# A change to a kernel

A Trainium2 kernel in raw Bass. Each change is traced through the code before it is run; then its result is given, and at the end why.

## The inputs

From the reference program:

~~~python
kernel_name = 'mk_rec_standalone_d1_rec_r8_55eb64'
_drawn_inputs = setup_inputs
def setup_inputs(seed: int=0):
    np.random.seed(seed)
    _w = jnp.asarray
    def _rec_inputs():
        import jax
        import jax.numpy as jnp
        _rk = jax.random.key(seed)
        r_x = -0.000849101 + 1.0004 * jax.random.normal(jax.random.fold_in(_rk, 1), (512, 39, 16), jnp.float32)
        return r_x
    r_x = _rec_inputs()
    def _L0_rec_setup():
        import jax, jax.numpy as jnp
        import numpy as np
        LAYER_SIZES = [128, 128, 128]
        F0 = 39
        D = 16
        B = 256
        key = jax.random.key(seed)
        ks = jax.random.split(key, 4)
        field_nums = [F0, LAYER_SIZES[0] // 2, LAYER_SIZES[1] // 2]
        x = jax.random.normal(ks[0], (B, F0, D), dtype=jnp.float32)
        W0 = jax.random.normal(ks[1], (F0 * field_nums[0], LAYER_SIZES[0]), dtype=jnp.float32) * 0.05
        W1 = jax.random.normal(ks[2], (F0 * field_nums[1], LAYER_SIZES[1]), dtype=jnp.float32) * 0.05
        W2 = jax.random.normal(ks[3], (F0 * field_nums[2], LAYER_SIZES[2]), dtype=jnp.float32) * 0.05
        b0 = jnp.zeros((LAYER_SIZES[0],), jnp.float32)
        b1 = jnp.zeros((LAYER_SIZES[1],), jnp.float32)
        b2 = jnp.zeros((LAYER_SIZES[2],), jnp.float32)
        return {'x': x, 'W0': W0, 'W1': W1, 'W2': W2, 'b0': b0, 'b1': b1, 'b2': b2}
    _L0_rec_all = _L0_rec_setup()
    _L0_rec_in = {k: v for k, v in _L0_rec_all.items() if k in ('W0', 'W1', 'W2', 'b0', 'b1', 'b2')}
    del _L0_rec_all
    return {'r_x': r_x, 'L0_rec_W0': _L0_rec_in['W0'], 'L0_rec_W1': _L0_rec_in['W1'], 'L0_rec_W2': _L0_rec_in['W2'], 'L0_rec_b0': _L0_rec_in['b0'], 'L0_rec_b1': _L0_rec_in['b1'], 'L0_rec_b2': _L0_rec_in['b2']}
def setup_inputs(seed=0):
    import zlib
    import numpy as np
    out = dict(_drawn_inputs(seed))
    spreads = {'L0_rec_b0': (0.0, 0.308), 'L0_rec_b1': (0.0, 0.481), 'L0_rec_b2': (0.0, 0.486)}
    factors = {}
    for name, (base, spread) in spreads.items():
        noise = np.random.default_rng([zlib.crc32(name.encode()), seed]).standard_normal(out[name].shape)
        drawn = base * np.exp(spread * noise) if base else spread * noise
        out[name] = jnp.asarray(drawn.astype(out[name].dtype))
    for name, factor in factors.items():
        out[name] = (out[name] * factor).astype(out[name].dtype)
    return out
~~~

## The kernel

This version passes the check below.

~~~python
from contextlib import ExitStack
import concourse.bass as bass
from concourse import mybir
F32 = mybir.dt.float32
F32R = mybir.dt.float32r
ALU = mybir.AluOpType
ACT = mybir.ActivationFunctionType
AX_X = mybir.AxisListType.X
FIELDS = 39
DIM = 16
BATCH = 512
SIZE = 128
HALF = SIZE // 2
COLS = BATCH * DIM
N = 512
BLOCKS = COLS // N
PAIRS = BLOCKS // 2
LOOP = 4
assert LOOP % 2 == 0 and (BLOCKS - 4) % LOOP == 0
BB = N // DIM
T0 = -(-FIELDS * (FIELDS - 1) // 2 // 128) + 1
LOW_WEIGHTS = 64
SQUARE_FIELD = [*range(FIELDS), *range(LOW_WEIGHTS - FIELDS), *range(FIELDS), *range(LOW_WEIGHTS - FIELDS, FIELDS)]
T12 = -(-FIELDS // 2)
G = 2
TILES = (T0, T12, T12)
KINDS = ("VPWS", "PWPWPPVPPV", "PPWPVPPWPV")
G12 = len(KINDS[1])
SCHEDULE = "111112100122221001212222"
ORDER_0 = "11W 13W 10W 12V 16P 14W 15P 17W 18P 19V 00W 01P 02W 03S"
ORDER_1 = ("22W 27W 20W 21W 10P 11W 23P 12P 13W 24V 14P 25P 00V 01P 02W 15P 03S 16V 17P 18P 19V 26P "
           "28P 29V")
XREP_AT_0, SQUARE_AT_0, SQUARE_LOW_AT_0 = 9, 10, 12
XREP_AT_1, SQUARE_AT_1, SQUARE_LOW_AT_1 = 9, 10, 14
RELU0_AT_1 = 4
SPLIT2_AT_1 = 0
UNDER1_AT, UNDER2_AT = (0, 8), (1, 6)
WHOLE_RING, RAW_RING, HI_RING, LO_RING = 4, 4, 6, 4
V_LAG = 2
WARM = 12
BETWEEN = 10
XREP_AT = 5
SQUARE_AT = 9
SQUARE_LOW_AT = 12
RELU0_AT = 21
RELU1_AT = 0
RELU2_AT = 3
SUM1_AT = 7
SUM2_AT = 8
assert KINDS[1][-1] == KINDS[2][-1] == "V"
def steps(schedule):
    seen, full = [0, 0, 0], []
    for c in schedule:
        layer = int(c)
        full.append((layer, seen[layer], KINDS[layer][seen[layer]]))
        seen[layer] += 1
    assert seen == [len(k) for k in KINDS]
    return full
STEP = steps(SCHEDULE)
BEGIN = {-1: [(0, g, "W") for g in range(len(KINDS[0]))],
         0: [(int(e[0]), int(e[1]), e[2]) for e in ORDER_0.split()],
         1: [(int(e[0]), int(e[1]), e[2]) for e in ORDER_1.split()]}
def order(j):
    if isinstance(j, int):
        return [e for e in BEGIN.get(j, STEP) if 0 <= j + (1, 0, -1)[e[0]] < BLOCKS]
    return STEP
def before(kinds, j, pos):
    here = sum(e[2] in kinds for e in order(j)[:pos])
    if isinstance(j, int):
        return here + sum(e[2] in kinds for i in range(-1, j) for e in order(i))
    return before(kinds, 3, 0) + (j - 3) * sum(e[2] in kinds for e in STEP) + here
def at(j, name):
    return {"xrep": {0: XREP_AT_0, 1: XREP_AT_1}, "square": {0: SQUARE_AT_0, 1: SQUARE_AT_1},
            "square_low": {0: SQUARE_LOW_AT_0, 1: SQUARE_LOW_AT_1}}[name].get(
                j if isinstance(j, int) else 3, {"xrep": XREP_AT, "square": SQUARE_AT, "square_low": SQUARE_LOW_AT}[name])
def first_of(j, layer):
    return next(g for l, g, _ in order(j) if l == layer)
def tiles_of(layer, g):
    return range(G * g, min(G * g + G, TILES[layer]))
def rows_of(layer, t):
    if layer == 0:
        return 128 if t < T0 - 1 else len(SQUARE_FIELD)
    return 128
def row_fields():
    fields = [f for f in range(FIELDS) for _ in range(3)]
    return fields + list(range(128 - len(fields)))
def pair_places():
    fields = row_fields()
    room = [[(p, t) for t in range(T0 - 1) for p in range(128) if fields[p] == f] for f in range(FIELDS)]
    held = [[] for _ in range(FIELDS)]
    def put(pair, tried):
        for f in pair:
            if f not in tried:
                tried.add(f)
                if len(held[f]) < len(room[f]):
                    held[f].append(pair)
                    return True
                for other in list(held[f]):
                    if put(other, tried):
                        held[f].remove(other)
                        held[f].append(pair)
                        return True
        return False
    for a in range(FIELDS):
        for b in range(a + 1, FIELDS):
            assert put((a, b), set())
    return [(p, t, f, pair[0] + pair[1] - f) for f in range(FIELDS) for (p, t), pair in zip(room[f], held[f])]
def weight_places():
    place, n = {}, {"split": 0, "whole": 0}
    for layer, g, kind in sorted(STEP):
        for t in tiles_of(layer, g):
            if kind != "W":
                place[layer, t] = n["split"]
                n["split"] += 1
            elif layer:
                place[layer, t] = n["whole"]
                n["whole"] += 1
            else:
                place[layer, t] = t
    return place, n["split"], n["whole"]
PLACE, N_SPLIT, N_WHOLE = weight_places()
SPLIT_TILES = [[t for l, g, k in sorted(STEP) if l == layer and k != "W" for t in tiles_of(l, g)]
               for layer in range(3)]
SPLIT_FROM = [PLACE[layer, ts[0]] for layer, ts in enumerate(SPLIT_TILES)]
SPLIT_COUNT = [len(ts) for ts in SPLIT_TILES]
SPLIT0 = [(PLACE[0, tiles_of(0, g)[0]], tiles_of(0, g)) for g, k in enumerate(KINDS[0]) if k != "W"]
WHOLE_FROM = [None] + [min(PLACE[layer, t] for g, k in enumerate(KINDS[layer]) if k == "W" for t in tiles_of(layer, g))
                       for layer in (1, 2)]
FOLD = (range(0, G), range(G, 2 * G), range(2 * G, T0))
assert sorted(e[:2] for e in BEGIN[1]) == sorted(e[:2] for e in STEP)
assert sorted(e[:2] for e in BEGIN[0]) == sorted(e[:2] for e in STEP if e[0] < 2)
assert len(SPLIT0) > 0 and SPLIT_COUNT[1] <= 16 and SPLIT_COUNT[2] <= 16
def cin(nc, x, x0, w0a, w0b, w0c, w1, w2, w1_whole, w2_whole, b, out):
    with ExitStack() as ctx:
        def sb(name, shape, dt=F32):
            return ctx.enter_context(nc.sbuf_tensor(name, shape, dt))
        def psum(name, shape):
            return ctx.enter_context(nc.psum_tensor(name, shape, F32))
        def sem(name):
            return ctx.enter_context(nc.semaphore(name))
        w0_tail = sb("w0_tail", [128, T0 - 2 * G, SIZE])
        w_whole = sb("w_whole", [128, N_WHOLE, SIZE])
        w_hi = sb("w_hi", [128, N_SPLIT, SIZE], F32R)
        w_lo = sb("w_lo", [128, N_SPLIT, SIZE], F32R)
        bias = sb("bias", [128, 3])
        xfirst = sb("xfirst", [128, 1 + T0, N])
        xshift = xfirst[:, 1:1 + T0, :]
        xwide = sb("xwide", [128, 2, T12, N])
        z_whole = sb("z_whole", [128, WHOLE_RING, G, N])
        z_raw = sb("z_raw", [128, RAW_RING, G, N])
        z_hi = sb("z_hi", [128, HI_RING, G, N], F32R)
        z_lo = sb("z_lo", [128, LO_RING, G, N], F32R)
        squares = sb("squares", [128, N], F32R)
        direct = sb("direct", [128, 2, N])
        last = sb("last", [128, N])
        sums01 = sb("sums01", [128, BATCH])
        sums2 = sb("sums2", [128, BATCH])
        acc = [psum(f"acc{l}", [128, N]) for l in range(3)]
        h = [psum("h0", [128, N]), psum("h1", [128, N])]
        xrep_psum = psum("xrep_psum", [128, N])
        z_psum = psum("z_psum", [128, G, N])
        stage = [None, xwide[:, 1, T12 - 4:T12, :].rearrange("p a (b s) -> p (a b) s", s=SIZE),
                 xwide[:, 1, T12 - 8:T12 - 4, :].rearrange("p a (b s) -> p (a b) s", s=SIZE)]
        w0_head = sums2[:].rearrange("p (t s) -> p t s", s=SIZE)
        zeros = z_hi[:, HI_RING - 1, 0, :]
        w0_parts = z_raw[:].rearrange("p a g n -> p (a g n)")
        w0_part = [w0_parts[:, 2 * ts[0] * SIZE:2 * (ts[-1] + 1) * SIZE].rearrange("p (e t s) -> p e t s", e=2, s=SIZE)
                   for ts in FOLD]
        w0_in = [sem(f"w0_in{k}") for k in range(len(FOLD))]
        w0_folded = sem("w0_folded")
        w_staged = [None, sem("w1_staged"), sem("w2_staged")]
        w_whole_in = [None, sem("w1_whole_in"), sem("w2_whole_in")]
        w_hi_made = sem("w_hi_made")
        w_lo_made = sem("w_lo_made")
        w0_third_made = sem("w0_third_made")
        w1_lo_made = sem("w1_lo_made")
        w2_lo_made = sem("w2_lo_made")
        bias_in = sem("bias_in")
        xfirst_in = sem("xfirst_in")
        xlast_in = sem("xlast_in")
        xfirst_head_in = [sem("xfirst_head_in0"), sem("xfirst_head_in1")]
        xw_in = [[sem(f"xw_in{p}_{g}") for g in range(G12)] for p in range(2)]
        made = {k: sem(f"z_made_{k}") for k in "WPV"}
        hi_made = sem("hi_made")
        lo_made = {"P": sem("lo_made_P"), "V": sem("lo_made_V")}
        square_x_in = sem("square_x_in")
        square_made = sem("square_made")
        square_lo_made = sem("square_lo_made")
        square_used = sem("square_used")
        whole_used = sem("whole_used")
        split_used = sem("split_used")
        xrep_ready = sem("xrep_ready")
        h_ready = [sem("h0_ready"), sem("h1_ready")]
        acc_read = [sem(f"acc_read{l}") for l in range(3)]
        summed = sem("summed")
        zero_set = sem("zero_set")
        zeros_made = sem("zeros_made")
        out_sent = sem("out_sent")
        def step_of(pair, par):
            return 2 * pair + 1 + par
        def slot(kinds, pair, par, pos, ring):
            j = step_of(pair, par)
            return before(kinds, j if isinstance(j, int) else 3 + par, pos) % ring
        for kinds, ring in (("W", WHOLE_RING), ("P", RAW_RING), ("PV", HI_RING), ("PV", LO_RING)):
            assert LOOP * sum(e[2] in kinds for e in STEP) % ring == 0
        def w0_of(ts):
            first, tensor = (0, w0_head) if ts[-1] < 2 * G else (2 * G, w0_tail)
            return tensor[:, ts[0] - first:ts[-1] + 1 - first, :]
        def has_squares(j):
            return not isinstance(j, int) or (0, len(KINDS[0]) - 1, "S") in order(j)
        def place_of(j, layer):
            return [e[:2] for e in order(j)].index((layer, len(KINDS[layer]) - 1))
        def made_all(j, layer):
            at = max(i for i, e in enumerate(order(j)) if e[0] == layer and e[2] != "S")
            kind = order(j)[at][2]
            return made[kind], before(kind, j, at) + 1
        def ready(eng, semaphore, value):
            if not isinstance(value, int) or value > 0:
                eng.wait_ge(semaphore, value)
        def take(eng, z, hi, lo, layer, g):
            n = len(tiles_of(layer, g))
            return eng.tensor_tensor(lo[:, 0:n, :], z[:, 0:n, :], hi[:, 0:n, :].bitcast(F32), ALU.subtract)
        block = ctx.enter_context(nc.Block())
        @block.sync
        def _(sp):
            def load_first(j, landed, slots=range(1 + T0), tile=xfirst):
                src = bass.AP(x0.tensor, x0.offset + 128 * (1 + T0) * N * j + N * slots[0],
                              [[(1 + T0) * N, 128], [1, len(slots) * N]])
                sp.dma_start(tile[:, slots[0]:slots[-1] + 1, :], src).then_inc(landed, 16)
            def load_wide(j, half, g):
                src = bass.AP(x.tensor, x.offset + 128 * T12 * N * j + 128 * G * N * g, [[G * N, 128], [1, G * N]])
                sp.dma_start(xwide[:, half, G * g:G * (g + 1), :], src).then_inc(xw_in[half][g], 16)
            def refill(pair, par):
                j = step_of(pair, par)
                for pos, (layer, g, kind) in enumerate(order(j)):
                    if layer == 0 and g == len(KINDS[0]) - 1 and not (isinstance(j, int) and j + 2 >= BLOCKS):
                        sp.wait_ge(*made_all(j, 0))
                        load_first(j + 2, xfirst_in, range(0, T0))
                        if kind == "S":
                            sp.wait_ge(square_lo_made, before("S", j, pos) + 1)
                        load_first(j + 2, square_x_in, range(T0, 1 + T0))
                    if layer == 2 and not (isinstance(j, int) and j + 1 >= BLOCKS):
                        sp.wait_ge(made[kind], before(kind, j, pos) + 1)
                        load_wide(j + 1, par, g)
            load_first(0, xfirst_head_in[0], range(0, 1 + G))
            sp.dma_start(w0_part[0], w0a).then_inc(w0_in[0], 16)
            sp.dma_start(w0_part[1], w0b).then_inc(w0_in[1], 16)
            load_first(0, xfirst_head_in[1], range(1 + G, 1 + 2 * G))
            sp.dma_start(w0_part[2], w0c).then_inc(w0_in[2], 16)
            sp.dma_start(bias[:], b).then_inc(bias_in, 16)
            load_first(0, xfirst_in, range(1 + 2 * G, T0))
            load_first(0, xlast_in, range(T0, 1 + T0))
            wide = [g for layer, g, _ in order(0) if layer == 1]
            load_wide(0, 0, wide[0])
            sp.dma_start(w_whole[:, 0:WHOLE_FROM[2], :], w1_whole).then_inc(w_whole_in[1], 16)
            load_wide(0, 0, wide[1])
            sp.dma_start(stage[1][:, 0:SPLIT_COUNT[1], :], w1).then_inc(w_staged[1], 16)
            for g in wide[2:]:
                load_wide(0, 0, g)
            sp.wait_ge(*made_all(-1, 0))
            load_first(1, xfirst_head_in[0], range(0, 1 + G))
            load_first(1, xfirst_head_in[1], range(1 + G, 1 + 2 * G))
            load_first(1, xfirst_in, range(1 + 2 * G, T0))
            load_first(1, square_x_in, range(T0, 1 + T0))
            sp.dma_start(stage[2][:, 0:SPLIT_COUNT[2], :], w2).then_inc(w_staged[2], 16)
            sp.dma_start(w_whole[:, WHOLE_FROM[2]:N_WHOLE, :], w2_whole).then_inc(w_whole_in[2], 16)
            for g in range(G12 - 4):
                load_wide(1, 1, g)
            sp.wait_ge(*made_all(0, 0))
            load_first(2, xfirst_in, range(0, T0))
            sp.wait_ge(w1_lo_made, 2)
            sp.wait_ge(whole_used, before("W", 0, 8))
            for g in range(G12 - 2, G12):
                load_wide(1, 1, g)
            sp.wait_ge(square_lo_made, 1)
            load_first(2, square_x_in, range(T0, 1 + T0))
            sp.wait_ge(w2_lo_made, 2)
            sp.wait_ge(whole_used, before("W", 1, 4))
            for g in range(G12 - 4, G12 - 2):
                load_wide(1, 1, g)
            for par in range(2):
                refill(0, par)
            with sp.Fori(1, PAIRS - 2) as pair:
                for par in range(2):
                    refill(pair, par)
            for par in range(2):
                refill(PAIRS - 2, par)
            done = BATCH - BB
            sp.wait_ge(summed, 2 * BLOCKS - 1)
            sp.dma_start(out[0:HALF, :], sums01[HALF:SIZE, :]).then_inc(out_sent, 16)
            sp.dma_start(out[HALF:SIZE, :], sums01[0:HALF, :]).then_inc(out_sent, 16)
            sp.dma_start(out[SIZE:2 * SIZE, 0:done], sums2[:, 0:done]).then_inc(out_sent, 16)
            sp.wait_ge(summed, 2 * BLOCKS + 1)
            sp.dma_start(out[SIZE:2 * SIZE, done:BATCH], sums2[:, done:BATCH]).then_inc(out_sent, 16)
            sp.wait_ge(out_sent, 64)
        @block.vector
        def _(dve):
            def products(pair, par, pos):
                j = step_of(pair, par)
                layer, g, kind = order(j)[pos]
                if kind == "S":
                    return
                n = len(tiles_of(layer, g))
                rows = rows_of(layer, G * g)
                if layer == 0:
                    if isinstance(j, int) and j == -1:
                        if g < len(xfirst_head_in):
                            dve.wait_ge(xfirst_head_in[g], 16)
                        elif g == len(xfirst_head_in):
                            dve.wait_ge(xfirst_in, 16)
                        else:
                            dve.wait_ge(xlast_in, 16)
                    elif isinstance(j, int) and j == 0:
                        if g == 0:
                            dve.wait_ge(xrep_ready, 1)
                        if g < len(xfirst_head_in):
                            dve.wait_ge(xfirst_head_in[g], 32)
                        else:
                            dve.wait_ge(xfirst_in, 32)
                    elif g == 0:
                        dve.wait_ge(xrep_ready, j + 1)
                        dve.wait_ge(xfirst_in, 16 * (j + 2))
                    if isinstance(j, int) and j < 0:
                        in0 = xfirst[0:rows, 0:1, :].to_broadcast([rows, n, N])
                    else:
                        in0 = xrep_psum[0:rows, None, :].to_broadcast([rows, n, N])
                    in1 = xshift[0:rows, G * g:G * g + n, :]
                    if g == len(KINDS[0]) - 1:
                        in0 = in1
                elif layer == 1:
                    if g == first_of(j, 1):
                        dve.wait_ge(h_ready[0], 2 * (j + 1))
                    dve.wait_ge(xw_in[1 - par % 2][g], 16 * (pair + par // 2 + par % 2 + 1))
                    in0 = h[0][:, None, :].to_broadcast([128, n, N])
                    in1 = xwide[:, 1 - par % 2, G * g:G * g + n, :]
                else:
                    if g == first_of(j, 2):
                        dve.wait_ge(h_ready[1], 2 * j)
                    in0 = h[1][:, None, :].to_broadcast([128, n, N])
                    in1 = xwide[:, par % 2, G * g:G * g + n, :]
                number = before(kind, j, pos)
                if kind == "W":
                    ready(dve, whole_used, number - WHOLE_RING + 1)
                    dst = z_whole[0:rows, slot("W", pair, par, pos, WHOLE_RING), 0:n, :]
                elif kind == "P":
                    ready(dve, lo_made["P"], number - RAW_RING + 1)
                    dst = z_raw[0:rows, slot("P", pair, par, pos, RAW_RING), 0:n, :]
                else:
                    ready(dve, lo_made["V"], number)
                    dst = z_psum[0:rows, 0:n, :]
                nc.vector.tensor_tensor(dst, in0, in1, ALU.mult).then_inc(made[kind], 1)
            def subtract(pair, par, pos):
                j = step_of(pair, par)
                layer, g, _ = order(j)[pos]
                number = before("PV", j, pos)
                dve.wait_ge(hi_made, number + 1)
                ready(dve, split_used, number - LO_RING + 1)
                take(nc.vector, z_psum,
                     z_hi[:, slot("PV", pair, par, pos, HI_RING)],
                     z_lo[:, slot("PV", pair, par, pos, LO_RING)], layer, g).then_inc(lo_made["V"], 1)
            def sum_direct(j, half):
                dve.wait_ge(acc_read[1], j + 1)
                nc.vector.tensor_reduce(sums01[:, bass.ds(BB * j, BB)],
                                        direct[:, half, :].rearrange("p (b d) -> p b d", d=DIM),
                                        AX_X, ALU.add).then_inc(summed, 1)
            def sum_last(j):
                dve.wait_ge(acc_read[2], j + 1)
                nc.vector.tensor_reduce(sums2[:, bass.ds(BB * j, BB)],
                                        last[:].rearrange("p (b d) -> p b d", d=DIM),
                                        AX_X, ALU.add).then_inc(summed, 1)
            def sum_last_half(k):
                dve.wait_ge(acc_read[2], BLOCKS + k)
                first = BB * (BLOCKS - 1) + BB // 2 * k
                nc.vector.tensor_reduce(sums2[:, first:first + BB // 2],
                                        last[:, N // 2 * k:N // 2 * (k + 1)].rearrange("p (b d) -> p b d", d=DIM),
                                        AX_X, ALU.add).then_inc(summed, 1)
            def step(pair, par):
                j = step_of(pair, par)
                late = []
                if (not isinstance(j, int) or j > 1) and order(j - 1)[-1][2] == "V":
                    late.append((V_LAG - 1, *((pair, par - 1) if par else (pair - LOOP // 2, LOOP - 1)), len(order(j - 1)) - 1))
                for pos, (layer, g, kind) in enumerate(order(j)):
                    while late and (kind == "V" or pos > late[0][0]):
                        subtract(*late.pop(0)[1:])
                    if isinstance(j, int) and (j, pos) == UNDER1_AT:
                        split_under(1, w1_lo_made, len(SPLIT0) + 1)
                    if isinstance(j, int) and (j, pos) == UNDER2_AT:
                        split_under(2, w2_lo_made, len(SPLIT0) + 2)
                    if pos == SUM1_AT and not (isinstance(j, int) and j < 1):
                        sum_direct(j - 1, par % 2)
                    if pos == SUM2_AT and not (isinstance(j, int) and j < 2):
                        sum_last(j - 2)
                    products(pair, par, pos)
                    if kind == "V":
                        late.append((pos + (1 if isinstance(j, int) and j == 0 else V_LAG), pair, par, pos))
                kept = order(j)[-1][2] == "V" and not (isinstance(j, int) and j == 0)
                for p in late[:-1] if kept else late:
                    subtract(*p[1:])
            def split_under(layer, made_low, hi_count):
                under, n = slice(HALF, 128), SPLIT_COUNT[layer] - 1
                dve.wait_ge(w_hi_made, hi_count)
                nc.vector.tensor_tensor(w_hi[under, SPLIT_FROM[layer] + n, :], stage[layer][under, n, :],
                                        w_hi[under, SPLIT_FROM[layer] + n, :].bitcast(F32),
                                        ALU.subtract).then_inc(made_low, 1)
            def fold(k):
                ts = FOLD[k]
                dve.wait_ge(w0_in[k], 16)
                nc.vector.tensor_tensor(w0_of(ts), w0_part[k][:, 0], w0_part[k][:, 1], ALU.add).then_inc(w0_folded, 1)
            zero = z_whole[:, WHOLE_RING - 1, 0, :]
            nc.vector.memset(zero, 0.0).then_inc(zero_set, 1)
            dve.wait_ge(zero_set, 1)
            nc.vector.tensor_copy(zeros, zero).then_inc(zeros_made, 1)
            dve.wait_ge(zeros_made, 1)
            products(-1, 0, 0)
            fold(0)
            fold(1)
            products(-1, 0, 1)
            fold(2)
            for pos in range(2, len(order(-1))):
                products(-1, 0, pos)
            a, third = SPLIT0[-1][0], slice(LOW_WEIGHTS, LOW_WEIGHTS + FIELDS)
            dve.wait_ge(w_hi_made, len(SPLIT0))
            nc.vector.tensor_tensor(w_hi[third, a, :], w0_of([T0 - 1])[third, 0, :], w_hi[third, a, :].bitcast(F32),
                                    ALU.subtract).then_inc(w0_third_made, 1)
            step(-1, 1)
            for par in range(2):
                step(0, par)
            with dve.Fori(0, (BLOCKS - 4) // LOOP) as turn:
                for par in range(LOOP):
                    step(LOOP // 2 * turn + 1, par)
            for par in range(2):
                step(PAIRS - 1, par)
            subtract(PAIRS - 1, 1, len(order(BLOCKS)) - 1)
            for k in range(2):
                sum_last_half(k)
        @block.gpsimd
        def _(pool):
            def subtract(pair, par, pos):
                j = step_of(pair, par)
                layer, g, _ = order(j)[pos]
                number = before("PV", j, pos)
                if has_squares(j) and not any(e[2] == "P" for e in order(j)[at(j, "square_low"):pos]) and pos >= at(j, "square_low"):
                    pool.wait_ge(square_lo_made, before("S", j, place_of(j, 0)) + 1)
                pool.wait_ge(hi_made, number + 1)
                ready(pool, split_used, number - LO_RING + 1)
                take(nc.gpsimd, z_raw[:, slot("P", pair, par, pos, RAW_RING)],
                     z_hi[:, slot("PV", pair, par, pos, HI_RING)],
                     z_lo[:, slot("PV", pair, par, pos, LO_RING)], layer, g).then_inc(lo_made["P"], 1)
            def square_low(j):
                n = before("S", j, place_of(j, 0))
                pool.wait_ge(lo_made["P"], before("P", j, at(j, "square_low")))
                pool.wait_ge(square_made, 2 * n + 2)
                nc.gpsimd.tensor_tensor(squares[0:FIELDS, :], xshift[0:FIELDS, T0 - 1, :],
                                        squares[0:FIELDS, :].bitcast(F32), ALU.subtract).then_inc(square_lo_made, 1)
            def step(pair, par):
                j = step_of(pair, par)
                for pos, (layer, g, kind) in enumerate(order(j)):
                    if isinstance(j, int) and j == 1 and pos == SPLIT2_AT_1:
                        split_layer(2, len(SPLIT0) + 2).then_inc(w2_lo_made, 1)
                    if pos == at(j, "square_low") and has_squares(j):
                        square_low(j)
                    if kind == "P":
                        subtract(pair, par, pos)
            def split(raw, a, n, rows, hi_count):
                pool.wait_ge(w_hi_made, hi_count)
                return nc.gpsimd.tensor_tensor(w_lo[0:rows, a:a + n, :], raw, w_hi[0:rows, a:a + n, :].bitcast(F32),
                                               ALU.subtract)
            def split_layer(layer, hi_count):
                n = SPLIT_COUNT[layer] - 1
                return split(stage[layer][:, 0:n, :], SPLIT_FROM[layer], n, 128, hi_count)
            for i, (a, ts) in enumerate(SPLIT0[:-1]):
                split(w0_of(ts), a, len(ts), 128, i + 1).then_inc(w_lo_made, 1)
            split_layer(1, len(SPLIT0) + 1).then_inc(w1_lo_made, 1)
            step(-1, 1)
            for par in range(2):
                step(0, par)
            with pool.Fori(0, (BLOCKS - 4) // LOOP) as turn:
                for par in range(LOOP):
                    step(LOOP // 2 * turn + 1, par)
            for par in range(2):
                step(PAIRS - 1, par)
        @block.tensor
        def _(pe):
            def contract(pair, par, pos):
                j = step_of(pair, par)
                layer, g, kind = order(j)[pos]
                ts = tiles_of(layer, g)
                last_g = g == len(KINDS[layer]) - 1
                first_g = g == first_of(j, layer)
                bank = 0 if isinstance(j, int) and (layer, j) == (2, BLOCKS) else layer
                dst = acc[bank][:, :]
                number = before(kind, j, pos)
                def matmul(w, z, t, first, final):
                    rows = rows_of(layer, t)
                    if w is None:
                        weights = w0_of([t])[0:rows, 0, :]
                    else:
                        weights = w[0:rows, PLACE[layer, t] - (SPLIT_FROM[layer] if w is stage[layer] else 0), :]
                    return nc.tensor.matmul(dst, weights, z[0:rows, t - G * g, :],
                                            start=first and first_g and t == G * g,
                                            stop=final and t == TILES[layer] - 1)
                stacked = ts[-1] if layer and last_g else None
                if first_g:
                    if isinstance(j, int) and (layer, j) == (2, BLOCKS):
                        pe.wait_ge(acc_read[0], BLOCKS)
                    else:
                        ready(pe, acc_read[layer], j + (1, 0, -1)[layer])
                if kind == "W":
                    pe.wait_ge(made["W"], number + 1)
                    z = z_whole[:, slot("W", pair, par, pos, WHOLE_RING)]
                    w = None if layer == 0 else w_whole
                    if layer and isinstance(j, int) and j == layer - 1 and g == first_of(j, layer):
                        pe.wait_ge(w_whole_in[layer], 16)
                    if layer and KINDS[layer][g] != "W":
                        pe.wait_ge(w_staged[layer], 16)
                        w = stage[layer]
                    for t in ts:
                        mm = matmul(w, z, t, True, True)
                    mm.then_inc(whole_used, 1)
                    return
                if isinstance(j, int) and layer == 0 and j in (0, 1):
                    pe.wait_ge(w_lo_made, len(SPLIT0) - 1)
                    pe.wait_ge(w0_third_made, 1)
                if isinstance(j, int) and (layer, j) == (1, 0):
                    pe.wait_ge(w1_lo_made, 2)
                if isinstance(j, int) and (layer, j) == (2, 1):
                    pe.wait_ge(w2_lo_made, 2)
                if kind == "S":
                    pe.wait_ge(square_lo_made, number + 1)
                    matmul(w_hi, squares[:, None, :], ts[0], True, True).then_inc(square_used, 1)
                    return
                pe.wait_ge(hi_made, before("PV", j, pos) + 1)
                hi = z_hi[:, slot("PV", pair, par, pos, HI_RING)]
                for t in ts:
                    matmul(w_hi, hi, t, True, False)
                for t in ts:
                    if t != stacked:
                        matmul(w_lo, hi, t, False, False)
                pe.wait_ge(lo_made[kind], number + 1)
                lo = z_lo[:, slot("PV", pair, par, pos, LO_RING)]
                for t in ts:
                    mm = matmul(w_hi, lo, t, False, True)
                mm.then_inc(split_used, 1)
            def step(pair, par):
                for pos in range(len(order(step_of(pair, par)))):
                    contract(pair, par, pos)
            pe.wait_ge(zeros_made, 1)
            for _ in range(WARM):
                nc.tensor.matmul(acc[2][:, :], zeros[:, 0:SIZE], zeros, start=True, stop=True)
            for pos in range(len(order(-1))):
                if pos < len(FOLD):
                    pe.wait_ge(w0_folded, pos + 1)
                contract(-1, 0, pos)
            for _ in range(BETWEEN):
                nc.tensor.matmul(acc[2][:, :], zeros[:, 0:SIZE], zeros, start=True, stop=True)
            step(-1, 1)
            for par in range(2):
                step(0, par)
            with pe.Fori(0, (BLOCKS - 4) // LOOP) as turn:
                for par in range(LOOP):
                    step(LOOP // 2 * turn + 1, par)
            for par in range(2):
                step(PAIRS - 1, par)
        @block.scalar
        def _(act):
            def high_part(pair, par, pos):
                j = step_of(pair, par)
                layer, g, kind = order(j)[pos]
                n = len(tiles_of(layer, g))
                rows = rows_of(layer, G * g)
                act.wait_ge(made[kind], before(kind, j, pos) + 1)
                ready(act, split_used, before("PV", j, pos) - HI_RING + 1)
                if kind == "P":
                    src = z_raw[0:rows, slot("P", pair, par, pos, RAW_RING), 0:n, :]
                else:
                    src = z_psum[0:rows, 0:n, :]
                nc.scalar.copy(z_hi[0:rows, slot("PV", pair, par, pos, HI_RING), 0:n, :], src).then_inc(hi_made, 1)
            def relu(dst, src, layer, rows):
                return nc.scalar.activation(dst, src, ACT.Relu, bias=bias[rows, layer:layer + 1])
            def wait_acc(layer, j):
                at = place_of(j, layer)
                if order(j)[at][2] == "W":
                    act.wait_ge(whole_used, before("W", j, at) + 1)
                elif order(j)[at][2] == "S":
                    act.wait_ge(square_used, before("S", j, at) + 1)
                else:
                    act.wait_ge(split_used, before("PV", j, at) + 1)
            def copy_xrep(j):
                if isinstance(j, int) and j == 0:
                    act.wait_ge(xfirst_head_in[0], 32)
                else:
                    act.wait_ge(xfirst_in, 16 * (j + 2))
                if not isinstance(j, int) or j > 0:
                    act.wait_ge(*made_all(j - 1, 0))
                nc.scalar.copy(xrep_psum[:], xfirst[:, 0, :]).then_inc(xrep_ready, 1)
            def square(j):
                n, rows = before("S", j, place_of(j, 0)), len(SQUARE_FIELD)
                act.wait_ge(square_x_in, 16 * (n + 1))
                ready(act, square_used, n)
                nc.scalar.activation(squares[0:rows, :], xshift[0:rows, T0 - 1, :], ACT.Square).then_inc(square_made, 1)
            def square_whole(j):
                act.wait_ge(square_made, 2 * before("S", j, place_of(j, 0)) + 1)
                nc.scalar.activation(xshift[0:FIELDS, T0 - 1, :], xshift[0:FIELDS, T0 - 1, :],
                                     ACT.Square).then_inc(square_made, 1)
            def relu0(j, half):
                wait_acc(0, j)
                if not isinstance(j, int) or j >= 0:
                    act.wait_ge(*made_all(j, 1))
                a = acc[0]
                relu(h[0][0:HALF, :], a[0:HALF, :], 0, slice(0, HALF)).then_inc(h_ready[0], 1)
                relu(h[0][HALF:, :], a[0:HALF, :], 0, slice(0, HALF)).then_inc(h_ready[0], 1)
                relu(direct[HALF:, half, :], a[HALF:, :], 0, slice(HALF, SIZE)).then_inc(acc_read[0], 1)
            def relu1(j, half):
                wait_acc(1, j - 1)
                if not isinstance(j, int) or j > 1:
                    act.wait_ge(*made_all(j - 1, 2))
                a = acc[1]
                relu(h[1][0:HALF, :], a[HALF:, :], 1, slice(HALF, SIZE)).then_inc(h_ready[1], 1)
                relu(h[1][HALF:, :], a[HALF:, :], 1, slice(HALF, SIZE)).then_inc(h_ready[1], 1)
                relu(direct[0:HALF, half, :], a[0:HALF, :], 1, slice(0, HALF)).then_inc(acc_read[1], 1)
            def relu2(j):
                wait_acc(2, j - 1)
                relu(last[:], acc[2][:, :], 2, slice(0, SIZE)).then_inc(acc_read[2], 1)
            def relu2_half(k):
                cols = slice(N // 2 * k, N // 2 * (k + 1))
                wait_acc(2, BLOCKS)
                relu(last[:, cols], acc[0][:, cols], 2, slice(0, SIZE)).then_inc(acc_read[2], 1)
            def step(pair, par):
                j = step_of(pair, par)
                def has(low, high):
                    return not isinstance(j, int) or low <= j <= high
                for pos, (layer, g, kind) in enumerate(order(j)):
                    if pos == at(j, "xrep") and has(0, BLOCKS - 2):
                        copy_xrep(j)
                    if pos == at(j, "square") and has(0, BLOCKS - 2):
                        square(j)
                    if pos == at(j, "square") + 1 and has(0, BLOCKS - 2):
                        square_whole(j)
                    if pos == RELU0_AT and has(1, BLOCKS - 2):
                        relu0(j, par % 2)
                    if isinstance(j, int) and (j, pos) == (1, RELU0_AT_1):
                        relu0(0, 1)
                    if isinstance(j, int) and j == 1 and pos == SPLIT2_AT_1:
                        split_layer(2)
                    if pos == RELU1_AT and has(1, BLOCKS):
                        relu1(j, par % 2)
                    if pos == RELU2_AT and has(2, BLOCKS):
                        relu2(j)
                    if kind in "PV":
                        high_part(pair, par, pos)
            def split(raw, a, n, rows):
                nc.scalar.copy(w_hi[0:rows, a:a + n, :], raw).then_inc(w_hi_made, 1)
            def split_layer(layer):
                act.wait_ge(w_staged[layer], 16)
                split(stage[layer][:, 0:SPLIT_COUNT[layer], :], SPLIT_FROM[layer], SPLIT_COUNT[layer], 128)
            act.wait_ge(w0_folded, len(FOLD))
            for a, ts in SPLIT0:
                split(w0_of(ts), a, len(ts), 128)
            act.wait_ge(bias_in, 16)
            relu0(-1, 0)
            split_layer(1)
            step(-1, 1)
            for par in range(2):
                step(0, par)
            with act.Fori(0, (BLOCKS - 4) // LOOP) as turn:
                for par in range(LOOP):
                    step(LOOP // 2 * turn + 1, par)
            for par in range(2):
                step(PAIRS - 1, par)
            for k in range(2):
                relu2_half(k)
def kernel(r_x, L0_rec_W0, L0_rec_W1, L0_rec_W2, L0_rec_b0, L0_rec_b1, L0_rec_b2):
    import numpy as np
    import concourse.bacc as bacc
    from concourse.bass_utils import run_bass_kernel_spmd
    x = np.asarray(r_x).transpose(1, 0, 2).reshape(FIELDS, BLOCKS, N).transpose(1, 0, 2)
    w0 = np.asarray(L0_rec_W0).reshape(FIELDS, FIELDS, SIZE)
    w0a = np.zeros((128, T0, SIZE), np.float32)
    w0b = np.zeros((128, T0, SIZE), np.float32)
    x0 = np.zeros((BLOCKS, 128, 1 + T0, N), np.float32)
    x0[:, :, 0] = x[:, row_fields()]
    for p, t, own, other in pair_places():
        x0[:, p, 1 + t] = x[:, other]
        w0a[p, t] = w0[own, other]
        w0b[p, t] = w0[other, own]
    for p, f in enumerate(SQUARE_FIELD):
        x0[0 if p < FIELDS else 1:, p, T0] = x[0 if p < FIELDS else 1:, f]
        w0a[p, T0 - 1] = w0[f, f]
    pairs = [(t, T12 + t if t < T12 - 1 else t) for t in range(T12)]
    def tiled(w):
        w = w.reshape(FIELDS, HALF, SIZE)
        return w[pairs].reshape(T12, 128, SIZE).transpose(1, 0, 2)
    def some(w, layer, whole):
        return w[:, [t for g, k in enumerate(KINDS[layer]) if (k == "W") == whole for t in tiles_of(layer, g)]]
    def swapped(w):
        return np.concatenate([w[..., HALF:], w[..., :HALF]], axis=-1)
    w1 = tiled(swapped(np.asarray(L0_rec_W1)))
    w2 = tiled(np.asarray(L0_rec_W2))
    arrays = {
        "x": np.repeat(x[:, pairs].reshape(BLOCKS, G12, G, 2, N).transpose(0, 1, 3, 2, 4), HALF, axis=2),
        "x0": x0,
        **{name: np.stack([w0a[:, ts[0]:ts[-1] + 1], w0b[:, ts[0]:ts[-1] + 1]], axis=1)
           for name, ts in zip(("w0a", "w0b", "w0c"), FOLD)},
        "w1": some(w1, 1, False),
        "w2": some(w2, 2, False),
        "w1_whole": some(w1, 1, True),
        "w2_whole": some(w2, 2, True),
        "b": np.stack([np.asarray(L0_rec_b0), swapped(np.asarray(L0_rec_b1)), np.asarray(L0_rec_b2)], axis=1),
    }
    arrays = {k: np.ascontiguousarray(v) for k, v in arrays.items()}
    nc = bacc.Bacc("TRN2", target_bir_lowering=False, num_devices=1,
                   dynamic_dma_scratch_size=1024)
    args = [nc.dram_tensor(k, v.shape, F32, kind="ExternalInput").ap() for k, v in arrays.items()]
    out = nc.dram_tensor("out", (2 * SIZE, BATCH), F32, kind="ExternalOutput").ap()
    cin(nc, *args, out)
    r = run_bass_kernel_spmd(nc, [arrays], core_ids=[0])
    return np.ascontiguousarray(r.results[0]["out"].T)
~~~

## The check

Each version is built for the chip and then run in the instruction-level simulator with its race detector on. The run must end, and the outputs must be finite and agree with the reference within bounds. A version can fail by a data race, a semaphore race, a deadlock, NaN or inf, wrong values, a read of memory that it has not written, or a refusal by the build. The simulator fills memory that was never written with NaN and refuses most reads of bytes that still belong to an earlier tile.

## Change 1, to the kernel above

~~~diff
--- before.py
+++ after.py
@@ -27,14 +27,14 @@
 KINDS = ("VPWS", "PWPWPPVPPV", "PPWPVPPWPV")
 G12 = len(KINDS[1])
 SCHEDULE = "111112100122221001212222"
-ORDER_0 = "11W 13W 10W 12V 16P 14W 15P 17W 18P 19V 00W 01P 02W 03S"
+ORDER_0 = "11W 13W 10W 12V 16P 14W 17W 15P 18W 19V 00W 01P 02W 03S"
 ORDER_1 = ("22W 27W 20W 21W 10P 11W 23P 12P 13W 24V 14P 25P 00V 01P 02W 15P 03S 16V 17P 18P 19V 26P "
            "28P 29V")
 XREP_AT_0, SQUARE_AT_0, SQUARE_LOW_AT_0 = 9, 10, 12
 XREP_AT_1, SQUARE_AT_1, SQUARE_LOW_AT_1 = 9, 10, 14
 RELU0_AT_1 = 4
 SPLIT2_AT_1 = 0
-UNDER1_AT, UNDER2_AT = (0, 8), (1, 6)
+UNDER2_AT = (1, 6)
 WHOLE_RING, RAW_RING, HI_RING, LO_RING = 4, 4, 6, 4
 V_LAG = 2
 WARM = 12
@@ -382,8 +382,6 @@
                 for pos, (layer, g, kind) in enumerate(order(j)):
                     while late and (kind == "V" or pos > late[0][0]):
                         subtract(*late.pop(0)[1:])
-                    if isinstance(j, int) and (j, pos) == UNDER1_AT:
-                        split_under(1, w1_lo_made, len(SPLIT0) + 1)
                     if isinstance(j, int) and (j, pos) == UNDER2_AT:
                         split_under(2, w2_lo_made, len(SPLIT0) + 2)
                     if pos == SUM1_AT and not (isinstance(j, int) and j < 1):
@@ -470,6 +468,12 @@
                 return split(stage[layer][:, 0:n, :], SPLIT_FROM[layer], n, 128, hi_count)
             for i, (a, ts) in enumerate(SPLIT0[:-1]):
                 split(w0_of(ts), a, len(ts), 128, i + 1).then_inc(w_lo_made, 1)
+            n = SPLIT_COUNT[1] - 1
+            pool.wait_ge(w_hi_made, len(SPLIT0) + 1)
+            pool.wait_ge(w_lo_made, len(SPLIT0) - 1)
+            nc.gpsimd.tensor_tensor(w_hi[HALF:, SPLIT_FROM[1] + n, :], stage[1][HALF:, n, :],
+                                    w_hi[HALF:, SPLIT_FROM[1] + n, :].bitcast(F32), ALU.subtract).then_inc(w1_lo_made, 1)
+            pool.wait_ge(w1_lo_made, 1)
             split_layer(1, len(SPLIT0) + 1).then_inc(w1_lo_made, 1)
             step(-1, 1)
             for par in range(2):
@@ -609,6 +613,8 @@
                 a = acc[0]
                 relu(h[0][0:HALF, :], a[0:HALF, :], 0, slice(0, HALF)).then_inc(h_ready[0], 1)
                 relu(h[0][HALF:, :], a[0:HALF, :], 0, slice(0, HALF)).then_inc(h_ready[0], 1)
+                if isinstance(j, int) and j < 0:
+                    split_layer(1)
                 relu(direct[HALF:, half, :], a[HALF:, :], 0, slice(HALF, SIZE)).then_inc(acc_read[0], 1)
             def relu1(j, half):
                 wait_acc(1, j - 1)
@@ -658,7 +664,6 @@
                 split(w0_of(ts), a, len(ts), 128)
             act.wait_ge(bias_in, 16)
             relu0(-1, 0)
-            split_layer(1)
             step(-1, 1)
             for par in range(2):
                 step(0, par)
~~~

### Trace

1. The hunks, in order.
- `ORDER_0`: 17 moves ahead of 15, and 18 turns from P to W. This touches the `z_whole`, `z_raw`, `z_hi` and `z_lo` slots, `before(...)` counts from block 0 on, and the weights used for group 18 at block 0.
- `UNDER1_AT` is deleted.
- The vector queue loses `split_under(1, w1_lo_made, ...)`.
- The pool queue gains a subtract into `w_hi[HALF:, SPLIT_FROM[1] + n, :]` from `stage[1]`, with waits on `w_hi_made`, `w_lo_made` and `w1_lo_made`.
- `relu0(-1, 0)` now calls `split_layer(1)` before the `direct` activation.
- The later `split_layer(1)` call on the scalar queue is removed.

2. Constants. T0 = 7, T12 = 20 and G12 = 10. `KINDS[1]` = "PWPWPPVPPV" has split groups 0, 2, 4, 5, 6, 7, 8, 9, so `SPLIT_COUNT[1]` = 16. Layer 0 takes split places 0 to 4, so `SPLIT_FROM[1]` = 5. Group 8 (tiles 16 and 17) has places 17 and 18, local tiles 12 and 13 of `stage[1]`. `SPLIT0` has three entries.

3. W numbers. `order(-1)` is four W entries, numbers 0 to 3. In the new block 0 they are 11W=4, 13W=5, 10W=6, 14W=7, 17W=8, 18W=9, 00W=10, 02W=11. Before the change 18 was P, and 17W=8 was the last layer-1 W of the block. The PV numbers are now 12V=0, 16P=1, 15P=2, 19V=3, 01P=4. The P numbers are 16P=0, 15P=1, 01P=2.

4. What does 18W read? In `contract`, `if layer and KINDS[layer][g] != "W":` is true, since `KINDS[1][8]` is P. So `pe.wait_ge(w_staged[layer], 16)` and `w = stage[layer]` follow. The matmuls read `stage[1][:, 12:14, :]`. `stage[1]` is `xwide[:, 1, T12 - 4:T12, :]`, with four 128-column weights to each 512-column tile. Local tiles 12 and 13 therefore lie in `xwide[:, 1, 19, 0:256]`. The bytes are written by the `w1` DMA and the wait covers them, so the first read is sound.

5. Who overwrites those bytes? The sync queue runs `for g in range(G12 - 2, G12): load_wide(1, 1, g)`, and g = 9 writes `xwide[:, 1, 18:20, :]`. Its guards are `sp.wait_ge(*made_all(0, 0))`, `sp.wait_ge(w1_lo_made, 2)` and `sp.wait_ge(whole_used, before("W", 0, 8))`.
The new first eight entries are 11W 13W 10W 12V 16P 14W 17W 15P, with five W, so the last wait asks for 4 + 5 = 9. `whole_used` reaches 9 when 17W (number 8) completes. 18W sits at position 8, just outside the counted prefix, and would need 10. In the earlier order the first eight also gave 9, and there 17W was the last reader through this path.

6. Does another wait cover 18W indirectly? `made_all(0, 0)` takes 02W at position 12, so it waits `made["W"]` >= 12. Vector's 02W product waits `whole_used` >= 11 - 4 + 1 = 8, which is 14W finished.
Other vector work before 02W: the 19V product waits `lo_made["V"]` >= 1, which vector itself gave for 12V. The 19V subtract has PV number 3, so `split_used` >= 0 and no wait is emitted. 01P has P number 2, so `ready` emits nothing. 00W waits `xrep_ready`, set by the scalar copy at position 9, and `whole_used` >= 7. None is a completion of 18W.

7. Scalar's work feeding these: the high parts of PV numbers 0 to 4 have thresholds number - 5, all non-positive, so no wait on the tensor queue. `copy_xrep(0)` waits only for DMA. The earlier `whole_used` wait in `relu0(-1)` concerns block -1. `w1_lo_made` = 2 comes from pool during set-up. No chain reaches 18W, so sync may send the g = 9 load while the tensor queue is still at 15P, which stands between 17W and 18W.

8. Could queue order close it? DMA does not wait on the tensor queue. The Trainium skill's overview states that engines are independent and synchronise only through semaphores, and that unsynchronised concurrent access to one memory is a real hazard. The suspicion stands: an unordered DMA write against a matmul weight read of `xwide[:, 1, 19, 0:256]`.

9. The pool hunk. It reads `w_hi[64:128, 20, :]`, written by scalar's `split_layer(1)`, the fourth `w_hi_made`, and waits `len(SPLIT0) + 1` = 4. All operands are SBUF and start at partition 64, legal for this engine. The in-place subtract is at the same addresses. The added `w1_lo_made` 1 and then 2 both come from pool, with a wait for 1 between them, and the readers wait for 2. The following `split_layer` covers only 15 tiles, so it does not read tile 15. This closes.

10. The scalar hunk. Can `split_layer(1)` inside `relu0(-1)` hang? Its wait `w_staged[1]` comes from a DMA that sync issues before `sp.wait_ge(*made_all(-1, 0))`, and none of the preceding sync entries waits. The delayed `acc_read[0]` is needed by the tensor queue only at 00W, and 16P already needs the split weights. `split_layer` is defined before `relu0(-1, 0)` is called. No cycle appears.

11. The ring shifts. `zeros` is `z_hi` slot 5; the first PV number 5 is now 10P of block 1. Its vector product comes after the 21W product of that block (number 15), which waits `whole_used` >= 12, past the `BETWEEN` matmuls. `w0_part` spans `z_raw` slots 0 and 1, and 16P and 15P take slots 0 and 1 behind vector's wait for `h_ready[0]` >= 2 at 11W, which scalar raises in `relu0(-1, 0)` after its own wait for `w0_folded` >= 3, so all folds are complete. In `square_low(0)`, `before("P", 0, 12)` = 3, all earlier on pool. `LOOP` ring assertions use `STEP`, which is unchanged.

12. The second stage. `before("W", 1, 4)` = 4 + 8 + 4 = 16 covers 20W (number 14), the only layer-2 W in block 1 that reads `stage[2]` besides 21W (number 15), which it also covers. That guard keeps up with the new count; the `stage[1]` guard with position 8 does not.

13. Weighing. The added pool and scalar work is ordered. The fault is in the guard on `load_wide(1, 1, 9)`, which is one W completion short of the new last reader of `stage[1]`. The missing order exists on every schedule; wrong values from overwritten weights would be only a possible consequence. The forecast is a data race between that load and 18W's matmuls.

Verdict before the run: it fails with a data race (chance of passing: 4 in 100).

### Result

The version failed with a data race.

~~~text
RaceCondition: Single-core race (core 0)
WRITE(xwide) without proper synchronization with prior op READ(xwide) which is PE instruction #58, but this WRITE is only synchronized with PE instructions through #51. The current op is SDMA packets on HWDGE queue of SP (qSPDynamicHW) engines 0,1,2,3,4,5,6,7,8,9,10,11,12,13,14,15 (#34 on engine 0).
Prior Instruction I-2069 :  PE Matmult wait:S[w1_staged]>=16 out=[dt.float32@acc1_set:[[512, 128], [1, 512]]] in=[dt.float32@z_whole_set+1024:[[4096, 128], [1, 512]], dt.float32@xwide_set+19968:[[20480, 128], [1, 128]]] start_tensor_calc=False stop_tensor_calc=False tile_size=(128, 128) tile_position=(0, 0) 
Current Instruction I-90 :  SP DMACopy out=[dt.float32@xwide_set+19456:[[20480, 128], [1, 1024]]] in=[dt.float32@x_set+2490368:[[1024, 128], [1, 1024]]] queue=qSPDynamicHW mode=Copy oob_is_err=True cce_op=AluOpType.bypass single_packet=False ant_dge_precooked=True  update:S[xw_in1_9]+=16
~~~

## Trying a fix

Steps 5 to 7 found this fault. The prior READ at `xwide_set+19968` is 18W's first weight tile, PE instruction #58. The current WRITE at 19456 is `load_wide(1, 1, 9)`, ordered only through #51: its wait reaches 9, where 18W needs 10.

~~~diff
--- before.py
+++ after.py
@@ -270,5 +270,5 @@
             load_first(2, xfirst_in, range(0, T0))
             sp.wait_ge(w1_lo_made, 2)
-            sp.wait_ge(whole_used, before("W", 0, 8))
+            sp.wait_ge(whole_used, before("W", 0, 9))
             for g in range(G12 - 2, G12):
                 load_wide(1, 1, g)
~~~

The first nine entries of block 0 hold six W, so the wait becomes 4 + 6 = 10, the completion of 18W, the last reader of `stage[1]`. Nothing up to 18W needs a load that sync issues after this wait, so no deadlock is expected. The `stage[2]` guard already reaches 16 and covers 21W. What remains is a fault in the moved scalar or pool work that the race hid; their waits appear complete. Chance of passing: 92 in 100.

The patched version passed the check.

The run confirms that a wait for 10 completions orders `load_wide(1, 1, 9)` behind 18W, and no second fault appeared; the patched version was not run on a chip. The patch cures the fault and keeps the whole change. The g = 8 load, whose bytes 18W does not read, and the entries after the wait on the sync queue now also wait for 18W. The moved pool and scalar work passed only together with it. The `stage[2]` guard needs no mending.

## Why change 1 failed

The rule is the message's: a write must be synchronised with the earlier read. In the passing kernel 17W, at position 7, was the last matmul to read `stage[1]`, inside the eight counted entries, and 18P read `w_hi` and `w_lo` instead. The Trainium skill's overview calls unsynchronised concurrent access a real hazard, so a chip could multiply by field data instead of weights (not run).

The trace in hindsight. Step 5 decided it, by setting the guard's count against the one that 18W needs. Steps 6 and 7 excluded an indirect order. The patched version's pass supports the closings of steps 9 to 12 in the simulator: the pool subtract, the moved `split_layer(1)`, the ring shifts and the `stage[2]` guard, whose 4 + 8 + 4 = 16 recounts correctly.

To carry over. When a schedule edit makes another group read staged weights directly, recount every positional guard, such as `before("W", 0, 8)`, that releases the staging memory, and check that the new last reader falls inside the counted prefix or is ordered before the overwrite by another wait.
